# A change to a kernel

A Trainium2 kernel in Tile. Each change is traced through the code before it is run; then its result is given, and at the end why.

## The kernel

This version passes the check below. Parts that the changes do not touch are left out, as marked.

~~~python
import math
from contextlib import ExitStack
import concourse.bass as bass
import concourse.tile as tile
from concourse import mybir
from concourse.masks import make_identity, make_upper_triangular
from concourse._compat import with_exitstack
F32 = mybir.dt.float32
I32 = mybir.dt.int32
AF = mybir.ActivationFunctionType
OP = mybir.AluOpType
AX = mybir.AxisListType
PSUM = bass.MemoryType.PSUM
DRAM = bass.MemoryType.DRAM
DVE = mybir.EngineType.DVE
PE = mybir.EngineType.PE
P = 128
N = 3125
D = 256
KD = D // P
NT = 25
NP = NT * P
E = 50000
EP, EC = 125, 400
NB = 416
TB = 4
A_RBF, A_W, A_AT, A_FROM, AW = 0, 64, 65, 66, 67
B_EA, B_ONE, B_T, B_AT, B_FROM, BW = 0, 16, 17, 18, 19, 20
NEXP = 8
LOG2 = math.log(2.0)
BIG = 1.0e30
GROUP_BOUND = "a node tile's index is a sum of at most 24 comparisons"
BLOCKS = [(t, min(4, NT - t)) for t in range(0, NT, 4)]
CAP = math.ceil(1.25 * N / NEXP)
FLT_MAX = 3.4028234663852886e38
class Ctx:
    pass
def bcast(ap, n):
    return ap.rearrange("p (m o) -> p m o", o=1).to_broadcast([ap.shape[0], ap.shape[1], n])
def repeat(ap, n):
    return ap.rearrange("p (o m) -> p o m", o=1).to_broadcast([ap.shape[0], n, ap.shape[1]])
def load_rows(c, pool, src, name):
    n = src.shape[0]
    t = pool.tile([1, n], F32, name=name)
    c.nc.sync.dma_start(t, src.rearrange("(o n) -> o n", o=1))
    return t
def load_bcast(c, pool, src, name):
    n = src.shape[0]
    t = pool.tile([P, n], F32, name=name)
    c.nc.sync.dma_start(t, src.rearrange("(o n) -> o n", o=1).to_broadcast([P, n]))
    return t
def load_w(c, pool, src, name, **kw):
    k, n = src.shape
    p = min(k, P)
    t = pool.tile([p, k // p, n], F32, name=name, **kw)
    c.nc.sync.dma_start(t, src.rearrange("(c p) n -> p c n", p=p))
    return t
def load_cols(c, pool, ps, src, name):
    nc = c.nc
    flat = src if len(src.shape) == 1 else src.rearrange("e n -> (e n)")
    m = flat.shape[0] // P
    rows = pool.tile([m, P], F32, name=name + "_r")
    nc.sync.dma_start(rows, flat.rearrange("(m p) -> m p", p=P))
    pt = ps.tile([P, m], F32, name="pcols")
    nc.tensor.transpose(pt, rows, c.ident[:m, :m])
    t = pool.tile([P, m], F32, name=name)
    nc.vector.tensor_copy(t, pt)
    return t
def layernorm(c, residual):
    nc, tc = c.nc, c.tc
    with tc.tile_pool(name="ln", bufs=3) as wp, tc.tile_pool(name="ln1", bufs=1) as w1, tc.tile_pool(
        name="lnps", bufs=3, space=PSUM
    ) as pp:
        mv = w1.tile([P, NT, 2], F32, name="mv")
        for t in range(NT):
            st = wp.tile([P, 6], F32, name="st")
            nc.vector.bn_stats(st, c.x[:, t, :])
            nc.vector.bn_aggr(mv[:, t, :], st)
        rstd = w1.tile([P, NT], F32, name="rstd")
        root = nc.scalar.activation(rstd, mv[:, :, 1], AF.Sqrt, bias=c.eps[:, 0:1])
        nc.vector.reciprocal(rstd, rstd)
        for t in range(NT):
            y = wp.tile([P, D], F32, name="y")
            nc.vector.tensor_scalar(
                y, c.x[:, t, :], mv[:, t, 0:1], rstd[:, t : t + 1], op0=OP.subtract, op1=OP.mult
            )
            pt = pp.tile([P, KD, P], F32, name="pt")
            for k in range(KD):
                nc.tensor.transpose(pt[:, k, :], y[:, k * P : (k + 1) * P], c.ident)
            nc.scalar.copy(c.yT[:, :, t * P : (t + 1) * P], pt)
            if residual:
                nc.vector.tensor_add(c.x[:, t, :], c.x[:, t, :], y)
    return root
def dense(c, ps, t, w, brow=None):
    nc = c.nc
    for k in range(KD):
        nc.tensor.matmul(
            ps, c.yT[:, k, t * P : (t + 1) * P], w[:, k, :], start=(k == 0),
            stop=(k == KD - 1 and brow is None),
        )
    if brow is not None:
        nc.tensor.matmul(ps, c.ones[0:1, :], brow, start=False, stop=True)
def ssp(c, wp, out, ps, b, n):
    nc = c.nc
    a = wp.tile([P, 512], F32, name="ssp_a")
    nc.scalar.activation(a[:, :n], ps, AF.Abs, bias=b)
    nc.scalar.activation(a[:, :n], a[:, :n], AF.Exp, scale=-1.0)
    nc.scalar.activation(a[:, :n], a[:, :n], AF.Ln, bias=1.0)
    r = wp.tile([P, 512], F32, name="ssp_r")
    nc.vector.tensor_scalar(r[:, :n], ps, b, 0.0, op0=OP.add, op1=OP.max)
    nc.vector.scalar_tensor_tensor(out, r[:, :n], -LOG2, a[:, :n], op0=OP.add, op1=OP.add)
def groups_of(c, grp, b, n, engine):
    _, regs = c.nc.values_load_multi_w_load_instructions(
        grp[0:1, b : b + n], engines=[engine], min_val=0, max_val=NT - 1,
        skip_runtime_bounds_check_because=GROUP_BOUND,
    )
    return regs
def at(ap, reg):
    return ap[:, bass.ds(reg, 1), :].rearrange("p a d -> p (a d)")
def gather(c, out, table, idx):
    c.nc.gpsimd.indirect_dma_start(
        out=out, out_offset=None, in_=table, in_offset=bass.IndirectOffsetOnAxis(ap=idx, axis=0)
    )
def one_hot(c, out, to):
    c.nc.vector.tensor_scalar(out, c.iota, to, None, op0=OP.is_equal)
def edge_places(c, keep, cp, wp, pp, key, other, rec, width, grp):
    nc = c.nc
    ki = cp.tile([EP, EC], I32, name="ki")
    oi = cp.tile([EP, EC], I32, name="oi")
    nc.sync.dma_start(ki, key.rearrange("(p c) -> p c", p=EP))
    nc.sync.dma_start(oi, other.rearrange("(p c) -> p c", p=EP))
    pad = cp.tile([P, width], F32, name="pad")
# ... lines 133 to 135 left out
    rows = rec.rearrange("(t p) w -> p t w", p=P)
    for t0 in range(0, NB, NB // 4):
        nc.scalar.dma_start(rows[:, t0 : t0 + NB // 4, :], repeat(pad, NB // 4))
    ti = cp.tile([EP, EC], I32, name="ti")
    gf = cp.tile([EP, EC], F32, name="gf")
    lf = cp.tile([EP, EC], F32, name="lf")
    of = cp.tile([EP, EC], F32, name="of")
    nc.vector.tensor_single_scalar(ti, ki, 7, op=OP.logical_shift_right)
# ... lines 144 to 147 left out
    cnt = cp.tile([EP, NT], F32, name="cnt")
    for g in range(NT):
        m = wp.tile([EP, EC], F32, name="m")
        nc.vector.tensor_scalar(m, gf, float(g), None, op0=OP.is_equal)
        nc.vector.tensor_reduce(cnt[:, g : g + 1], m, AX.X, OP.add)
    tri = cp.tile([P, P], F32, name="tri")
    make_upper_triangular(nc, tri, val=1.0, diag=False)
    pre = pp.tile([EP, NT], F32, name="pre")
    nc.tensor.matmul(pre, tri[:EP, :EP], cnt, start=True, stop=True)
    tot = pp.tile([EP, NT], F32, name="tot")
    nc.tensor.matmul(tot, c.ones[:EP, :EP], cnt, start=True, stop=True)
    ni = cp.tile([EP, NT], I32, name="ni")
    nf = cp.tile([EP, NT], F32, name="nf")
    nc.vector.tensor_scalar_add(ni, tot, float(P - 1))
    nc.vector.tensor_single_scalar(ni, ni, 7, op=OP.logical_shift_right)
    nc.vector.tensor_copy(nf, ni)
    one = cp.tile([EP, EC], F32, name="one")
    nc.vector.memset(one, 1.0)
    first = cp.tile([EP, NT], F32, name="first")
    nc.vector.tensor_tensor_scan(first, one[:, :NT], nf, 0.0, op0=OP.mult, op1=OP.add)
    nc.vector.tensor_sub(first, first, nf)
    off = cp.tile([EP, NT], F32, name="off")
    nc.vector.scalar_tensor_tensor(off, first, float(P), pre, op0=OP.mult, op1=OP.add)
    nc.vector.tensor_scalar_add(off, off, -1.0)
    bi = cp.tile([1, NB], F32, name="bi")
    nc.gpsimd.iota(bi, pattern=[[1, NB]], base=0, channel_multiplier=0, allow_small_or_imprecise_dtypes=True)
    gr = cp.tile([1, NB], F32, name="gr")
# ... lines 175 to 178 left out
    pos = cp.tile([EP, EC], F32, name="pos")
    nc.vector.memset(pos, 0.0)
    for g in range(NT):
        m = wp.tile([EP, EC], F32, name="m")
        nc.vector.tensor_scalar(m, gf, float(g), None, op0=OP.is_equal)
        r = wp.tile([EP, EC], F32, name="r")
        nc.vector.tensor_tensor_scan(r, one, m, 0.0, op0=OP.mult, op1=OP.add)
        nc.vector.scalar_tensor_tensor(r, r, off[:, g : g + 1], m, op0=OP.add, op1=OP.mult)
        nc.vector.tensor_add(pos, pos, r)
    posi = keep.tile([EP, EC], I32, name="posi")
    nc.vector.tensor_copy(posi, pos)
    return posi, lf, of
def put_records(c, rec, rc, posi, group):
    nc, tc = c.nc, c.tc
    for j in range(posi.shape[1]):
        st = nc.gpsimd.indirect_dma_start(
            out=rec, out_offset=bass.IndirectOffsetOnAxis(ap=posi[:, j : j + 1], axis=0),
            in_=rc[:, j, :], in_offset=None,
        )
        tc.declare_no_dep(st.ins, group=group, reason="rows of other edges")
        tc.add_to_no_dep_group(group, st.ins)
def records_by_dst(c, I, keep):
    nc, tc = c.nc, c.tc
    CH = 8
    with tc.tile_pool(name="rb1", bufs=1) as cp, tc.tile_pool(name="rb", bufs=2) as wp, tc.tile_pool(
        name="rbps", bufs=1, space=PSUM
    ) as pp:
        posi, lf, of = edge_places(c, keep, cp, wp, pp, I["dst"], I["src"], c.rec_b, BW, c.grp_b)
# ... lines 207 to 209 left out
        atb = cp.tile([P, KD, P], F32, name="atb")
        nc.vector.tensor_copy(atb, bcast(at3, P))
        pv = pp.tile([P, P + 1], F32, name="pv")
# ... lines 213 to 216 left out
        v3 = cp.tile([P, P + 1], F32, name="v3")
        nc.vector.tensor_copy(v3, pv)
        ea128 = I["edge_attr_128"].rearrange("(p c) d -> p c d", p=EP)
        rc = keep.tile([EP, EC, BW], F32, name="rc")
# ... lines 221 to 226 left out
        for c0 in range(0, EC, CH):
            cs = slice(c0, c0 + CH)
            a3 = wp.tile([EP, CH, P], F32, name="a3")
            nc.sync.dma_start(a3, ea128[:, cs, :])
            nc.vector.tensor_mul(a3, a3, repeat(v3[:EP, :P], CH))
            tr = wp.tile([EP, CH], F32, name="tr")
# ... lines 233 to 235 left out
def l0_gnn(c, I):
    nc, tc = c.nc, c.tc
    CH = 20
    with tc.tile_pool(name="l0", bufs=1) as cp, tc.tile_pool(name="rbk", bufs=1) as bp:
# ... lines 240 to 246 left out
        with tc.tile_pool(name="ra1", bufs=1) as rp, tc.tile_pool(name="ra", bufs=2) as rw:
            wgt = rp.tile([EP, EC], F32, name="wgt")
            nc.sync.dma_start(wgt, I["edge_weight1"].rearrange("(p c) o -> p (c o)", p=EP))
            with tc.tile_pool(name="raps", bufs=1, space=PSUM) as pp:
                posi, lf, of = edge_places(c, rp, rp, rw, pp, I["src"], I["dst"], c.rec_a, AW, c.grp_a)
            root = layernorm(c, residual=True)
            with tc.tile_pool(name="l0ps0", bufs=2, space=PSUM) as pp:
                bf1 = load_cols(c, cp, pp, I["L0_gnn_bf1"], "bf1")
                bo1 = load_cols(c, cp, pp, I["L0_gnn_bo1"], "bo1")
                for t in range(NT):
                    ph = pp.tile([P, D], F32, name="ph")
                    dense(c, ph, t, w_in)
                    h = rw.tile([P, D], F32, name="h")
# ... lines 260 to 263 left out
            for c0 in range(0, EC, CH):
                cs = slice(c0, c0 + CH)
                rc = rw.tile([EP, CH, AW], F32, name="rc", bufs=3)
# ... lines 267 to 271 left out
        both = nc.scalar.preload_act_table_set("natural_log_exp_and_others")
        tc.add_manual_dep(
# ... lines 274 to 277 left out
        with tc.issue_after(both.ins), tc.tile_pool(name="l0a", bufs=1) as ap, tc.tile_pool(
            name="l0w", bufs=2
        ) as wp:
            acc = ap.tile([P, NT, D], F32, name="acc")
            nc.vector.memset(acc, 0.0)
            rows = c.rec_a.rearrange("(t p) w -> p t w", p=P)
            with tc.tile_pool(name="l0ps", bufs=2, space=PSUM) as pp:
                for b in range(0, NB, TB):
                    rb = wp.tile([P, TB, AW], F32, name="rb", bufs=4)
                    nc.sync.dma_start(rb, rows[:, b : b + TB, :])
                    idx = wp.tile([P, TB], I32, name="idx0", bufs=4)
# ... lines 289 to 291 left out
                    for j in range(TB):
                        g = wp.tile([P, D], F32, name="g0", bufs=12)
# ... lines 294 to 297 left out
                    pr = pp.tile([64, TB, P], F32, name="pr", bufs=1)
                    for j in range(TB):
                        nc.tensor.transpose(pr[:, j, :], rb[:, j, A_RBF : A_RBF + 64], c.ident)
                    rT = wp.tile([64, TB * P], F32, name="rT")
                    nc.scalar.copy(rT, pr.rearrange("p j e -> p (j e)"))
                    sT = wp.tile([P, KD, TB * P], F32, name="sT")
                    for k in range(KD):
                        p1 = pp.tile([P, TB * P], F32, name="p1")
                        nc.tensor.matmul(p1, wf1[:, 0, k * P : (k + 1) * P], rT, start=True, stop=True)
                        ssp(c, wp, sT[:, k, :], p1, bf1[:, k : k + 1], TB * P)
                    for j in range(TB):
                        p2 = pp.tile([P, D], F32, name="p2")
# ... lines 310 to 312 left out
                        msg = wp.tile([P, D], F32, name="msg0")
# ... lines 314 to 316 left out
                        oh = wp.tile([P, P], F32, name="oh0")
                        one_hot(c, oh, rb[:, j, A_AT : A_AT + 1])
                        p3 = pp.tile([P, D], F32, name="p3")
# ... lines 320 to 322 left out
            with tc.tile_pool(name="l0ps2", bufs=2, space=PSUM) as pp:
                for t0, nt in BLOCKS:
                    n = nt * P
                    mT = wp.tile([P, KD, 512], F32, name="mT")
                    for k in range(KD):
                        pt = pp.tile([P, 4, P], F32, name="ptm")
# ... lines 329 to 331 left out
                    sT = wp.tile([P, KD, 512], F32, name="sT")
                    for m in range(KD):
                        p1 = pp.tile([P, 512], F32, name="p1")
# ... lines 335 to 339 left out
                    for j in range(nt):
                        p2 = pp.tile([P, D], F32, name="p2")
# ... lines 342 to 345 left out
def logits_of(c, cp, w, brow, name):
    nc, tc = c.nc, c.tc
    lg = cp.tile([P, NT, NEXP], F32, name=name)
    with tc.tile_pool(name=name + "ps", bufs=1, space=PSUM) as pp:
        pl = pp.tile([P, NT, NEXP], F32, name="plg")
        for t in range(NT):
            dense(c, pl[:, t, :], t, w, brow)
        nc.vector.tensor_copy(lg, pl)
    return lg
def softmax8(c, cp, lg):
    nc = c.nc
    mx = cp.tile([P, NT], F32, name="mx")
    nc.vector.tensor_reduce(mx, lg, AX.X, OP.max)
    pr = cp.tile([P, NT, NEXP], F32, name="pr8")
    nc.vector.tensor_sub(pr, lg, bcast(mx, NEXP))
    nc.scalar.activation(pr, pr, AF.Exp)
    sm = cp.tile([P, NT], F32, name="sm")
    nc.vector.tensor_reduce(sm, pr, AX.X, OP.add)
    nc.vector.reciprocal(sm, sm)
    nc.vector.tensor_mul(pr, pr, bcast(sm, NEXP))
    return pr
def top8(c, cp, v):
    nc = c.nc
    mx = cp.tile([P, NT, NEXP], F32, name="top_v")
    ix = cp.tile([P, NT, NEXP], mybir.dt.uint32, name="top_i")
    for t in range(NT):
        nc.vector.max(mx[:, t, :], v[:, t, :])
        nc.vector.max_index(ix[:, t, :], mx[:, t, :], v[:, t, :])
    xf = cp.tile([P, NT, NEXP], F32, name="top_f")
    nc.vector.tensor_copy(xf, ix)
    return mx, xf
def one_hot8(c, cp, xf, r, name):
    nc = c.nc
    oh = cp.tile([P, NT, NEXP], F32, name=name)
    nc.vector.tensor_tensor(
        oh, repeat(c.iota[:, :NEXP], NT), xf[:, :, r : r + 1].to_broadcast([P, NT, NEXP]), OP.is_equal
    )
    return oh
def combine2(c, cp, xf, w0, w1):
    nc = c.nc
    comb = one_hot8(c, cp, xf, 0, "oh_a")
    ohb = one_hot8(c, cp, xf, 1, "oh_b")
    nc.vector.tensor_mul(comb, comb, bcast(w0, NEXP))
    nc.vector.tensor_mul(ohb, ohb, bcast(w1, NEXP))
    nc.vector.tensor_add(comb, comb, ohb)
    return comb
def add_biases(c, comb, b, name):
    nc, tc = c.nc, c.tc
    with tc.tile_pool(name=name, bufs=2) as wp, tc.tile_pool(name=name + "ps", bufs=2, space=PSUM) as pp:
        bt = wp.tile([NEXP, D], F32, name="bt", bufs=1)
        nc.sync.dma_start(bt, b)
        for t in range(NT):
            pt = pp.tile([NEXP, P], F32, name="pcT")
            nc.tensor.transpose(pt, comb[:, t, :], c.ident)
            cT = wp.tile([NEXP, P], F32, name="cT")
            nc.scalar.copy(cT, pt)
            pb = pp.tile([P, D], F32, name="pbT")
            nc.tensor.matmul(pb, cT, bt, start=True, stop=True)
            nc.vector.tensor_add(c.x[:, t, :], c.x[:, t, :], pb)
def hidden(c, pp, hT, w, inT, n, m, act):
    nc = c.nc
    ph = pp.tile([P, 512], F32, name="ph", bufs=3)
    kc = w.shape[1]
    for k in range(kc):
        nc.tensor.matmul(ph[:, :n], w[:, k, m * P : (m + 1) * P], inT[:, k, :], start=(k == 0), stop=(k == kc - 1))
    act(hT[:, m, :n], ph[:, :n])
def expert_out(c, pp, hT, w, t0, nt, comb, e):
    nc = c.nc
    kc = w.shape[1]
    for j in range(nt):
        po = pp.tile([P, D], F32, name="po", bufs=3)
        for k in range(kc):
            nc.tensor.matmul(po, hT[:, k, j * P : (j + 1) * P], w[:, k, :], start=(k == 0), stop=(k == kc - 1))
        xt = c.x[:, t0 + j, :]
        nc.vector.scalar_tensor_tensor(xt, po, comb[:, t0 + j, e : e + 1], xt, op0=OP.mult, op1=OP.add)
def moe(c, I, pre, comb, hid):
    nc, tc = c.nc, c.tc
    w1n, b1n, w2n, b2n = pre
    mc = hid // P
    add_biases(c, comb, I[b2n], "moeb")
    with tc.tile_pool(name="moe1", bufs=1) as cp, tc.tile_pool(name="moe", bufs=2) as wp, tc.tile_pool(
        name="moeps", bufs=2, space=PSUM
    ) as pp:
        b1 = load_cols(c, cp, pp, I[b1n], "b1c")
        for e in range(NEXP):
            w1 = load_w(c, wp, I[w1n][e], "ew1")
            w2 = load_w(c, wp, I[w2n][e], "ew2")
            for t0, nt in BLOCKS:
                n = nt * P
                hT = wp.tile([P, mc, 512], F32, name="hT")
                for m in range(mc):
                    bias = b1[:, e * mc + m : e * mc + m + 1]
                    hidden(
                        c, pp, hT, w1, c.yT[:, :, t0 * P : t0 * P + n], n, m,
                        lambda o, i, bias=bias: nc.scalar.activation(o, i, AF.Gelu, bias=bias),
                    )
                expert_out(c, pp, hT, w2, t0, nt, comb, e)
def l0_ffn(c, I):
    nc, tc = c.nc, c.tc
    layernorm(c, residual=True)
    with tc.tile_pool(name="f0", bufs=1) as cp:
        rwT = cp.tile([P, KD, NEXP], F32, name="rwT")
        with tc.tile_pool(name="f0ps", bufs=1, space=PSUM) as pp:
            rw = cp.tile([NEXP, D], F32, name="rw")
            nc.sync.dma_start(rw, I["L0_ffn_router_w"])
            for k in range(KD):
                pt = pp.tile([P, NEXP], F32, name="prw")
                nc.tensor.transpose(pt, rw[:, k * P : (k + 1) * P], c.ident[:NEXP, :NEXP])
                nc.vector.tensor_copy(rwT[:, k, :], pt)
        lg = logits_of(c, cp, rwT, None, "lg0")
        pr = softmax8(c, cp, lg)
        mx, xf = top8(c, cp, pr)
        s = cp.tile([P, NT], F32, name="s2")
        nc.vector.tensor_add(s, mx[:, :, 0], mx[:, :, 1])
        nc.vector.tensor_scalar_max(s, s, 1e-12)
        nc.vector.reciprocal(s, s)
        w0 = cp.tile([P, NT], F32, name="w0")
        w1 = cp.tile([P, NT], F32, name="w1")
        nc.vector.tensor_mul(w0, mx[:, :, 0], s)
        nc.vector.tensor_mul(w1, mx[:, :, 1], s)
        comb = combine2(c, cp, xf, w0, w1)
        moe(c, I, ("L0_ffn_w1", "L0_ffn_b1", "L0_ffn_w2", "L0_ffn_b2"), comb, D)
def running_softmax(c, wp, pp, heads, lg, grp, ohT, nm, mrun):
    nc = c.nc
    n = TB * heads
    pT = pp.tile([n, P], F32, name="plT", bufs=1)
    nc.tensor.transpose(pT, lg, c.ident)
    lT = wp.tile([n, P], F32, name="lT")
    nc.scalar.copy(lT, pT)
    per = 512 // (heads * P)
    mo = wp.tile([P, TB, heads], F32, name="mo")
    mn = wp.tile([P, TB, heads], F32, name="mn")
    tm = wp.tile([P, TB, heads], F32, name="tm")
    for j0 in range(0, TB, per):
        pb = pp.tile([P, per * heads, P], F32, name="pb")
        for j in range(j0, j0 + per):
            o = (j - j0) * heads
            nc.tensor.matmul(
                pb[:, o : o + heads, :], c.ident, repeat(nm[:, j, :], heads), start=True, stop=False
            )
            for h in range(heads):
                nc.tensor.matmul(
                    pb[:, o + h, :], c.sel[:n, j * heads + h, :], lT, start=False, stop=(h == heads - 1)
                )
        nc.vector.tensor_reduce(tm[:, j0 : j0 + per, :].rearrange("p j h -> p (j h)"), pb, AX.X, OP.max)
    pm = pp.tile([P, TB, heads], F32, name="pm", bufs=1)
    for j in range(TB):
        m = at(mrun, grp[j])
        nc.vector.tensor_copy(mo[:, j, :], m)
        nc.vector.tensor_tensor(mn[:, j, :], mo[:, j, :], tm[:, j, :], OP.max)
        nc.vector.tensor_copy(m, mn[:, j, :])
        nc.tensor.matmul(pm[:, j, :], ohT[:, j, :], mn[:, j, :], start=True, stop=True)
    sc = wp.tile([P, TB, heads], F32, name="sc")
    nc.vector.tensor_sub(sc, mo, mn)
    nc.scalar.activation(sc, sc, AF.Exp)
    p = wp.tile([P, TB, heads], F32, name="pexp")
    nc.vector.tensor_sub(p, lg.rearrange("p (j h) -> p j h", j=TB), pm)
    nc.vector.tensor_scalar_min(p, p, 0.0)
    nc.scalar.activation(p, p, AF.Exp)
    return p, sc
def edge_masks(c, wp, pp, to):
    nc = c.nc
    oh = wp.tile([P, TB, P], F32, name="oh")
    po = pp.tile([P, TB, P], F32, name="poh", bufs=1)
    for j in range(TB):
        one_hot(c, oh[:, j, :], to[:, j : j + 1])
        nc.tensor.transpose(po[:, j, :], oh[:, j, :], c.ident)
    ohT = wp.tile([P, TB, P], F32, name="ohT")
    nc.scalar.copy(ohT, po)
    nm = wp.tile([P, TB, P], F32, name="nm")
    nc.gpsimd.tensor_scalar(nm, ohT, -1.0, BIG, op0=OP.add, op1=OP.mult)
    return oh, ohT, nm
def l1_gnn(c, I):
    nc, tc = c.nc, c.tc
    H, C = 4, 64
    CW = C + 1
    HW = H * CW
    layernorm(c, residual=False)
    with tc.tile_pool(name="l1", bufs=1) as cp, tc.tile_pool(name="l1w", bufs=2) as wp:
        acc = cp.tile([P, NT, HW + 17], F32, name="acc")
        xl = cp.tile([P, NT, D], F32, name="xl")
        xr = cp.tile([P, NT, D], F32, name="xr")
        mrun = cp.tile([P, NT, H], F32, name="mrun")
# ... lines 529 to 536 left out
        bias = load_rows(c, cp, I["L1_gnn_bias"], "bias1")
        att = load_bcast(c, cp, I["L1_gnn_att"].rearrange("h c -> (h c)"), "att")
        def score(out, pe):
            s = wp.tile([P, D], F32, name="s1")
            nc.scalar.copy(s, pe)
            nc.vector.scalar_tensor_tensor(s, pe, 0.2, s, op0=OP.mult, op1=OP.max)
            nc.vector.tensor_mul(s, s, att)
            nc.vector.tensor_reduce(out, s.rearrange("p (h c) -> p h c", h=H), AX.X, OP.add)
        with tc.tile_pool(name="l1ps0", bufs=2, space=PSUM) as pp:
            for t in range(NT):
                pl = pp.tile([P, D], F32, name="pxl")
# ... lines 548 to 550 left out
                pr = pp.tile([P, D], F32, name="pxr")
                dense(c, pr, t, w_r, b_r)
                nc.scalar.copy(xr[:, t, :], pr)
        rows = c.rec_b.rearrange("(t p) w -> p t w", p=P)
        with tc.tile_pool(name="l1ps", bufs=1, space=PSUM) as pp:
            for b in range(0, NB, TB):
                bs = slice(b, b + TB)
                rb = wp.tile([P, TB, BW], F32, name="rb1", bufs=4)
# ... lines 559 to 564 left out
                g = wp.tile([P, TB, D], F32, name="g1", bufs=3)
# ... lines 566 to 568 left out
                pa = pp.tile([16, TB, P], F32, name="pea")
                for j in range(TB):
                    nc.tensor.transpose(pa[:, j, :], rb[:, j, B_EA : B_EA + 16], c.ident)
                eaT = wp.tile([16, TB, P], F32, name="eaT")
                nc.scalar.copy(eaT, pa)
                lg = wp.tile([P, TB * H], F32, name="lg1")
                for j in range(TB):
                    pe = pp.tile([P, D], F32, name="pe1", bufs=2)
# ... lines 577 to 581 left out
                msg = wp.tile([P, TB, H, CW], F32, name="msg1")
                nc.scalar.copy(msg[:, :, :, C], p)
                for j in range(TB):
# ... lines 585 to 587 left out
                    ps = pp.tile([P, HW + 17], F32, name="ps1")
# ... lines 589 to 596 left out
        lat = cp.tile([P, NT, 16], F32, name="lat")
        rcnt = cp.tile([P, NT], F32, name="rcnt")
# ... lines 599 to 603 left out
        own = cp.tile([P, NT, H], F32, name="own")
        with tc.tile_pool(name="l1ps2", bufs=2, space=PSUM) as pp:
            for t in range(NT):
                pa = pp.tile([16, P], F32, name="pla")
                nc.tensor.transpose(pa, lat[:, t, :], c.ident)
                la = wp.tile([16, P], F32, name="la")
                nc.scalar.copy(la, pa)
                pe = pp.tile([P, D], F32, name="pe2")
# ... lines 612 to 615 left out
            mn = cp.tile([P, NT, H], F32, name="mn1")
# ... lines 617 to 622 left out
            den = cp.tile([P, NT, H], F32, name="den")
# ... lines 624 to 628 left out
            for t in range(NT):
                z = wp.tile([P, H, C], F32, name="z1")
                nc.vector.tensor_mul(z, ah[:, t, :, :C], bcast(mrun[:, t, :], C))
                q = wp.tile([P, H, C], F32, name="q1")
# ... lines 633 to 636 left out
                pr = pp.tile([P, D], F32, name="pres")
# ... lines 638 to 640 left out
                ex = wp.tile([P, D], F32, name="ex1")
# ... lines 642 to 648 left out
def l1_ffn(c, I):
    nc, tc = c.nc, c.tc
    layernorm(c, residual=False)
    with tc.tile_pool(name="f1", bufs=1) as cp:
        wg = load_w(c, cp, I["L1_ffn_Wg"], "wg")
        bg = load_rows(c, cp, I["L1_ffn_bg"], "bg")
        lg = logits_of(c, cp, wg, bg, "lg1f")
        mx, xf = top8(c, cp, lg)
        ex = cp.tile([P, NT], F32, name="ex2")
        nc.vector.tensor_sub(ex, mx[:, :, 1], mx[:, :, 0])
        nc.scalar.activation(ex, ex, AF.Exp)
        w0 = cp.tile([P, NT], F32, name="w0")
        w1 = cp.tile([P, NT], F32, name="w1")
        nc.vector.tensor_scalar_add(w0, ex, 1.0)
        nc.vector.reciprocal(w0, w0)
        nc.vector.tensor_mul(w1, ex, w0)
        comb = combine2(c, cp, xf, w0, w1)
        moe(c, I, ("L1_ffn_W1", "L1_ffn_b1", "L1_ffn_W2", "L1_ffn_b2"), comb, 1024)
def aggregate(c, wp, pp, acc, table, f):
    nc = c.nc
    for b in range(0, NB, TB):
        grp = groups_of(c, c.grp_b, b, TB, DVE)
        for j in range(TB):
            g = wp.tile([P, f], F32, name=f"g2_{f}", bufs=8)
            gather(c, g, table, c.src[:, b + j : b + j + 1])
            oh = wp.tile([P, P], F32, name="oh2", bufs=3)
            one_hot(c, oh, c.dst[:, b + j : b + j + 1])
            ps = pp.tile([P, f], F32, name="pagg", bufs=4)
            nc.tensor.matmul(ps, oh, g, start=True, stop=True)
            a = at(acc, grp[j])
            nc.vector.tensor_add(a, a, ps)
def l2_gnn(c, I):
    nc, tc = c.nc, c.tc
    layernorm(c, residual=False)
    with tc.tile_pool(name="l2", bufs=1) as cp, tc.tile_pool(name="l2w", bufs=3) as wp, tc.tile_pool(
        name="l2ps", bufs=1, space=PSUM
    ) as pp:
        w1 = load_w(c, cp, I["L2_gnn_W1"], "gw1")
        w2 = load_w(c, cp, I["L2_gnn_W2"], "gw2")
        w3 = load_w(c, cp, I["L2_gnn_W3"], "gw3")
        w4 = load_w(c, cp, I["L2_gnn_W4"], "gw4")
        b1 = load_bcast(c, cp, I["L2_gnn_b1"], "gb1")
        b2 = load_bcast(c, cp, I["L2_gnn_b2"], "gb2")
        b3 = load_rows(c, cp, I["L2_gnn_b3"], "gb3")
        b4 = load_rows(c, cp, I["L2_gnn_b4"], "gb4")
        s1 = cp.tile([P, NT, 128], F32, name="s1")
        s2 = cp.tile([P, NT, 64], F32, name="s2")
        s3 = cp.tile([P, NT, 64], F32, name="s3")
        s4 = cp.tile([P, NT, 128], F32, name="s4")
        def put(table, s, t):
            nc.sync.dma_start(table[t * P : (t + 1) * P, :], s[:, t, :])
        def turned(v, f, name):
            pt = pp.tile([f, P], F32, name="ptT" + str(f), bufs=1)
            nc.tensor.transpose(pt, v, c.ident)
            vT = wp.tile([f, P], F32, name=name)
            nc.scalar.copy(vT, pt)
            return vT
        for t in range(NT):
            ps = pp.tile([P, 128], F32, name="pn", bufs=2)
# ... lines 708 to 711 left out
        for t in range(NT):
            dv = c.dinv[:, t : t + 1]
            h = wp.tile([P, 128], F32, name="h2")
# ... lines 715 to 717 left out
            ps = pp.tile([P, 128], F32, name="pn", bufs=2)
# ... lines 719 to 722 left out
        for t in range(NT):
            dv = c.dinv[:, t : t + 1]
            z = wp.tile([P, 64], F32, name="z2")
# ... lines 726 to 729 left out
        for t in range(NT):
            dv = c.dinv[:, t : t + 1]
            z = wp.tile([P, 64], F32, name="z2")
            nc.vector.tensor_scalar(z, s3[:, t, :], dv, None, op0=OP.mult)
            zT = turned(z, 64, "z2T")
            ps = pp.tile([P, 128], F32, name="pn", bufs=2)
# ... lines 736 to 740 left out
        for t in range(NT):
            h = wp.tile([P, 128], F32, name="h2")
            nc.vector.tensor_scalar(h, s4[:, t, :], c.dinv[:, t : t + 1], None, op0=OP.mult)
            hT = turned(h, 128, "h2T")
            ps = pp.tile([P, D], F32, name="pn", bufs=2)
# ... lines 746 to 748 left out
def l2_ffn(c, I):
    nc, tc = c.nc, c.tc
    layernorm(c, residual=False)
    with tc.tile_pool(name="f2", bufs=1) as cp:
# ... lines 753 to 755 left out
        comb = softmax8(c, cp, lg)
        add_biases(c, comb, I["L2_ffn_bo"], "f2b")
        with tc.tile_pool(name="f2w", bufs=2) as wp, tc.tile_pool(name="f2ps", bufs=2, space=PSUM) as pp:
            aff = []
            for i in ("1", "2"):
# ... lines 761 to 763 left out
                sc = cp.tile([P, NEXP * KD], F32, name="sc" + i)
# ... lines 765 to 767 left out
                sh = cp.tile([P, NEXP * KD], F32, name="sh" + i)
# ... lines 769 to 772 left out
            for e in range(NEXP):
# ... lines 774 to 776 left out
                for t0, nt in BLOCKS:
                    n = nt * P
                    src = c.yT[:, :, t0 * P : t0 * P + n]
                    for w, (sc, sh), name in ((w1, aff[0], "h1T"), (w2, aff[1], "h2T")):
                        hT = wp.tile([P, KD, 512], F32, name=name)
# ... lines 782 to 791 left out
def l3_gnn(c, I):
    nc, tc = c.nc, c.tc
    SW = D + 1
    layernorm(c, residual=False)
    with tc.tile_pool(name="l3", bufs=1) as cp, tc.tile_pool(name="l3w", bufs=2) as wp:
        acc = cp.tile([P, NT, SW], F32, name="acc")
        mrun = cp.tile([P, NT, 1], F32, name="mrun")
# ... lines 799 to 803 left out
        wnT = cp.tile([P, KD, D], F32, name="wnT")
        with tc.tile_pool(name="l3ps0", bufs=2, space=PSUM) as pp:
            for k in range(KD):
                pt = pp.tile([P, KD, P], F32, name="pwn")
# ... lines 808 to 810 left out
            for t in range(NT):
                ph = pp.tile([P, D], F32, name="ph3")
                dense(c, ph, t, wnT, bn)
                h = wp.tile([P, SW], F32, name="h3")
                nc.scalar.copy(h[:, :D], ph)
                q = wp.tile([P, D], F32, name="q3")
# ... lines 817 to 819 left out
        with tc.tile_pool(name="l3ps", bufs=2, space=PSUM) as pp:
            for b in range(0, NB, TB):
                grp = groups_of(c, c.grp_b, b, TB, DVE)
                g = wp.tile([P, TB, SW], F32, name="g3", bufs=3)
# ... lines 824 to 826 left out
                lg = wp.tile([P, TB], F32, name="lg3")
# ... lines 828 to 830 left out
                msg = wp.tile([P, TB, SW], F32, name="msg3")
                nc.scalar.copy(msg[:, :, D], p.rearrange("p j h -> p (j h)"))
                for j in range(TB):
                    nc.vector.tensor_scalar(msg[:, j, :D], g[:, j, :D], p[:, j, :], None, op0=OP.mult)
                    ps = pp.tile([P, SW], F32, name="ps3")
# ... lines 836 to 838 left out
        rd = cp.tile([P, NT], F32, name="rd3")
        nc.vector.tensor_scalar_add(rd, acc[:, :, D], 1e-16)
        nc.vector.reciprocal(rd, rd)
        for t in range(NT):
            o = wp.tile([P, D], F32, name="o3")
            nc.vector.tensor_scalar(o, acc[:, t, :D], rd[:, t : t + 1], 0.0, op0=OP.mult, op1=OP.max)
            nc.vector.tensor_add(c.x[:, t, :], c.x[:, t, :], o)
def l3_ffn(c, I, out):
    nc, tc = c.nc, c.tc
    HID = 1024
    MC = HID // P
    layernorm(c, residual=False)
    with tc.tile_pool(name="f3", bufs=1) as cp:
# ... lines 852 to 855 left out
        mx, xf = top8(c, cp, pr)
        oh = one_hot8(c, cp, xf, 0, "oh_a")
        real = cp.tile([P, 1], F32, name="real")
        nc.gpsimd.iota(real, pattern=[[0, 1]], base=(NT - 1) * P, channel_multiplier=1, allow_small_or_imprecise_dtypes=True)
        nc.vector.tensor_scalar(real, real, float(N), None, op0=OP.is_lt)
        nc.vector.tensor_scalar(oh[:, NT - 1, :], oh[:, NT - 1, :], real, None, op0=OP.mult)
        place = cp.tile([P, NT, NEXP], F32, name="place")
        with tc.tile_pool(name="f3ps0", bufs=1, space=PSUM) as pp:
            b1 = load_cols(c, cp, pp, I["L3_ffn_b1"], "b13")
            tri = cp.tile([P, P], F32, name="tri3")
            make_upper_triangular(nc, tri, val=1.0, diag=True)
            pc = pp.tile([P, NT, NEXP], F32, name="pc")
            nc.tensor.matmul(pc, tri, oh, start=True, stop=True)
            pt = pp.tile([P, NT, NEXP], F32, name="ptot")
            nc.tensor.matmul(pt, c.ones, oh, start=True, stop=True)
            tot = cp.tile([P, NT, NEXP], F32, name="tot3")
            nc.vector.tensor_copy(tot, pt)
            one = cp.tile([P, NT], F32, name="one3")
            nc.vector.memset(one, 1.0)
            run = cp.tile([P, NEXP, NT], F32, name="run3")
# ... lines 876 to 880 left out
        pos = cp.tile([P, NT], F32, name="pos3")
        nc.vector.tensor_reduce(pos, place, AX.X, OP.add)
        nc.vector.tensor_scalar_add(pos, pos, -1.0)
        kept = cp.tile([P, NT], F32, name="kept")
        nc.vector.tensor_scalar(kept, pos, float(CAP), None, op0=OP.is_lt)
        nc.vector.tensor_scalar(kept[:, NT - 1 :], kept[:, NT - 1 :], real, None, op0=OP.mult)
        base = cp.tile([P, NT], F32, name="base")
        nc.vector.tensor_scalar(base, xf[:, :, 0], float(CAP), None, op0=OP.mult)
        row = cp.tile([P, NT], F32, name="row")
        nc.vector.tensor_scalar(row, pos, float(CAP - 1), 0.0, op0=OP.min, op1=OP.max)
        nc.vector.tensor_add(row, row, base)
        rowi = cp.tile([P, NT], I32, name="rowi")
        nc.vector.tensor_copy(rowi, row)
        spare = cp.tile([P, NT], F32, name="spare")
        nc.gpsimd.iota(spare, pattern=[[P, NT]], base=NEXP * CAP, channel_multiplier=1, allow_small_or_imprecise_dtypes=True)
        to = cp.tile([P, NT], F32, name="to")
# ... lines 897 to 899 left out
        toi = cp.tile([P, NT], I32, name="toi")
        nc.vector.tensor_copy(toi, to)
        wt = cp.tile([P, NT], F32, name="wt")
        nc.vector.tensor_mul(wt, mx[:, :, 0], kept)
        with tc.tile_pool(name="f3w", bufs=2) as wp, tc.tile_pool(name="f3ps", bufs=2, space=PSUM) as pp:
            zero = cp.tile([P, 2 * D], F32, name="zero")
# ... lines 906 to 912 left out
            for t in range(NT):
                pt = pp.tile([P, D], F32, name="pyt")
                y = wp.tile([P, D], F32, name="y3", bufs=4)
# ... lines 916 to 925 left out
            for e in range(NEXP):
                w1 = load_w(c, wp, I["L3_ffn_w1"][e], "ew1")
                w2 = load_w(c, wp, I["L3_ffn_w2"][e], "ew2")
                b2 = wp.tile([1, D], F32, name="b23")
                nc.sync.dma_start(b2, I["L3_ffn_b2"][e : e + 1, :])
                bT = wp.tile([P, KD, CAP], F32, name="bT")
                for s, n in parts:
                    bx = wp.tile([P, D], F32, name="bx", bufs=4)
                    nc.sync.dma_start(bx[:n, :], c.buf[e * CAP + s : e * CAP + s + n, :])
                    pt = pp.tile([P, D], F32, name="pyt")
# ... lines 936 to 938 left out
                hT = wp.tile([P, MC, 512], F32, name="hT")
# ... lines 940 to 945 left out
                for s, n in parts:
                    po = pp.tile([P, D], F32, name="po")
# ... lines 948 to 950 left out
                    yo = wp.tile([P, D], F32, name="yo")
                    nc.vector.tensor_copy(yo[:n, :], po[:n, :])
                    nc.sync.dma_start(c.ybuf[e * CAP + s : e * CAP + s + n, :], yo[:n, :])
            big = cp.tile([P, 2, D], F32, name="big")
            nc.vector.memset(big[:, 0, :], 10000.0)
            nc.vector.memset(big[:, 1, :], -10000.0)
            for t in range(NT):
                v = wp.tile([P, D], F32, name="v3o", bufs=4)
# ... lines 959 to 963 left out
                m = wp.tile([P, D], I32, name="mask3")
# ... lines 965 to 974 left out
def gnn_ffn_kernel(ctx: ExitStack, tc: tile.TileContext, I, out: bass.AP):
# ... lines 976 to 978 left out
    dp = ctx.enter_context(tc.tile_pool(name="dram", bufs=1, space=DRAM))
    cp = ctx.enter_context(tc.tile_pool(name="const", bufs=1))
    c.rec_a = dp.tile([NB * P, AW], F32, name="rec_a")
    c.rec_b = dp.tile([NB * P, BW], F32, name="rec_b")
    c.tab0 = dp.tile([NP, D], F32, name="tab0")
    c.tab1 = dp.tile([NP, D], F32, name="tab1")
    c.tab2a = dp.tile([NP, 128], F32, name="tab2a")
    c.tab2b = dp.tile([NP, 64], F32, name="tab2b")
    c.tab2c = dp.tile([NP, 64], F32, name="tab2c")
    c.tab2d = dp.tile([NP, 128], F32, name="tab2d")
    c.tab3 = dp.tile([NP, D + 1], F32, name="tab3")
    c.buf = dp.tile([NEXP * CAP + NP, D], F32, name="buf")
    c.ybuf = dp.tile([NEXP * CAP, D], F32, name="ybuf")
    c.x = cp.tile([P, NT, D], F32, name="x")
    nc.gpsimd.memset(c.x[:, NT - 1, :], 0.0)
    last = (NT - 1) * P
    for t0 in range(0, NT - 1, 6):
# ... lines 996 to 999 left out
    c.ident = cp.tile([P, P], F32, name="ident")
    make_identity(nc, c.ident)
    c.iota = cp.tile([P, P], F32, name="iota")
    nc.gpsimd.iota(c.iota, pattern=[[1, P]], base=0, channel_multiplier=0, allow_small_or_imprecise_dtypes=True)
    c.ones = cp.tile([P, P], F32, name="ones")
    nc.vector.memset(c.ones, 1.0)
    c.eps = cp.tile([P, 2], F32, name="eps")
    nc.vector.memset(c.eps[:, 0:1], 1e-5)
    nc.vector.memset(c.eps[:, 1:2], 1e-3)
    c.sel = cp.tile([16, 16, P], F32, name="sel")
    nc.vector.tensor_copy(c.sel, bcast(c.ident[:16, :16], P))
    c.yT = cp.tile([P, KD, NP], F32, name="yT")
    c.grp_a = cp.tile([1, NB], I32, name="grp_a")
    c.grp_b = cp.tile([1, NB], I32, name="grp_b")
    c.src = cp.tile([P, NB], I32, name="src")
    c.dst = cp.tile([P, NB], F32, name="dst")
    c.te = cp.tile([P, NB], F32, name="te")
    c.dinv = cp.tile([P, NT], F32, name="dinv")
# ... lines 1018 to 1025 left out
def kernel(**inputs):
# ... lines 1027 to 1031 left out
    for name, value in inputs.items():
        a = _np.ascontiguousarray(value)
        arrays[f"in_{name}_dram"] = a
        args[name] = nc.dram_tensor(
            f"in_{name}_dram", a.shape, mybir.dt.from_np(a.dtype), kind="ExternalInput"
        ).ap()
    out = nc.dram_tensor("out_0_dram", (N, D), F32, kind="ExternalOutput").ap()
# ... lines 1039 to 1043 left out
~~~

## The check

Each version is built for the chip and then run in the instruction-level simulator with its race detector on. The run must end, and the outputs must be finite and agree with the reference within bounds. A version can fail by a data race, a semaphore race, a deadlock, NaN or inf, wrong values, a read of memory that it has not written, or a refusal by the build. The simulator fills memory that was never written with NaN and refuses most reads of bytes that still belong to an earlier tile. Tile gives a tile its slot at its first write; tiles of one tag take their slots in the order in which the code first writes them, while other ready work may be reordered; a deadlock over slots is found when the kernel is built. The race detector takes semaphore waits and drains, with what follows from them, as order. Queue order serves between TensorE's matmuls and transposes, except in the row-tile case below; on another engine it does not order a compute instruction's write after an earlier compute instruction's read, whatever the distance. It also counts as data races, when nothing orders them, two engines on one PSUM bank and 32-partition quadrant, reads included; two matmuls from different row tiles of one tiling mode into one bank and quadrant; and two Pool instructions in which different Q7 cores both read or both write the same 16 partitions, the cores being counted from each operand's start partition. A wait on an engine's compute instruction covers its earlier compute instructions. Most reads of SBUF or PSUM bytes last written under another tensor's name are refused, padding included.

## Change 1, to the kernel above

~~~diff
--- before.py
+++ after.py
@@ -14,6 +14,7 @@
 DRAM = bass.MemoryType.DRAM
 DVE = mybir.EngineType.DVE
 PE = mybir.EngineType.PE
+SPE = mybir.EngineType.SP
 P = 128
 N = 3125
 D = 256
@@ -27,6 +28,8 @@
 A_RBF, A_W, A_AT, A_FROM, AW = 0, 64, 65, 66, 67
 B_EA, B_ONE, B_T, B_AT, B_FROM, BW = 0, 16, 17, 18, 19, 20
 NEXP = 8
+ST = 256
+NS = (2 * N + NEXP * (ST - 1)) // ST
 LOG2 = math.log(2.0)
 BIG = 1.0e30
 GROUP_BOUND = "a node tile's index is a sum of at most 24 comparisons"
@@ -66,7 +69,7 @@
     t = pool.tile([P, m], F32, name=name)
     nc.vector.tensor_copy(t, pt)
     return t
-def layernorm(c, residual):
+def layernorm(c, residual, ys=None):
     nc, tc = c.nc, c.tc
     with tc.tile_pool(name="ln", bufs=3) as wp, tc.tile_pool(name="ln1", bufs=1) as w1, tc.tile_pool(
         name="lnps", bufs=3, space=PSUM
@@ -80,7 +83,7 @@
         root = nc.scalar.activation(rstd, mv[:, :, 1], AF.Sqrt, bias=c.eps[:, 0:1])
         nc.vector.reciprocal(rstd, rstd)
         for t in range(NT):
-            y = wp.tile([P, D], F32, name="y")
+            y = wp.tile([P, D], F32, name="y") if ys is None else ys[:, t, :]
             nc.vector.tensor_scalar(
                 y, c.x[:, t, :], mv[:, t, 0:1], rstd[:, t : t + 1], op0=OP.subtract, op1=OP.mult
             )
@@ -109,9 +112,9 @@
     r = wp.tile([P, 512], F32, name="ssp_r")
     nc.vector.tensor_scalar(r[:, :n], ps, b, 0.0, op0=OP.add, op1=OP.max)
     nc.vector.scalar_tensor_tensor(out, r[:, :n], -LOG2, a[:, :n], op0=OP.add, op1=OP.add)
-def groups_of(c, grp, b, n, engine):
+def groups_of(c, grp, b, n, engine, top=NT - 1):
     _, regs = c.nc.values_load_multi_w_load_instructions(
-        grp[0:1, b : b + n], engines=[engine], min_val=0, max_val=NT - 1,
+        grp[0:1, b : b + n], engines=[engine], min_val=0, max_val=top,
         skip_runtime_bounds_check_because=GROUP_BOUND,
     )
     return regs
@@ -381,14 +384,6 @@
         oh, repeat(c.iota[:, :NEXP], NT), xf[:, :, r : r + 1].to_broadcast([P, NT, NEXP]), OP.is_equal
     )
     return oh
-def combine2(c, cp, xf, w0, w1):
-    nc = c.nc
-    comb = one_hot8(c, cp, xf, 0, "oh_a")
-    ohb = one_hot8(c, cp, xf, 1, "oh_b")
-    nc.vector.tensor_mul(comb, comb, bcast(w0, NEXP))
-    nc.vector.tensor_mul(ohb, ohb, bcast(w1, NEXP))
-    nc.vector.tensor_add(comb, comb, ohb)
-    return comb
 def add_biases(c, comb, b, name):
     nc, tc = c.nc, c.tc
     with tc.tile_pool(name=name, bufs=2) as wp, tc.tile_pool(name=name + "ps", bufs=2, space=PSUM) as pp:
@@ -418,32 +413,144 @@
             nc.tensor.matmul(po, hT[:, k, j * P : (j + 1) * P], w[:, k, :], start=(k == 0), stop=(k == kc - 1))
         xt = c.x[:, t0 + j, :]
         nc.vector.scalar_tensor_tensor(xt, po, comb[:, t0 + j, e : e + 1], xt, op0=OP.mult, op1=OP.add)
-def moe(c, I, pre, comb, hid):
+def route(c, cp, xf):
+    nc, tc = c.nc, c.tc
+    oh = [one_hot8(c, cp, xf, r, "oh_" + "ab"[r]) for r in range(2)]
+    real = cp.tile([P, 1], F32, name="real")
+    nc.gpsimd.iota(real, pattern=[[0, 1]], base=(NT - 1) * P, channel_multiplier=1, allow_small_or_imprecise_dtypes=True)
+    nc.vector.tensor_scalar(real, real, float(N), None, op0=OP.is_lt)
+    for o in oh:
+        nc.vector.tensor_scalar(o[:, NT - 1, :], o[:, NT - 1, :], real, None, op0=OP.mult)
+    both = cp.tile([P, NT, NEXP], F32, name="both")
+    nc.vector.tensor_add(both, oh[0], oh[1])
+    place = cp.tile([P, NT, NEXP], F32, name="place")
+    tot = cp.tile([P, NT, NEXP], F32, name="rtot")
+    with tc.tile_pool(name="rtps", bufs=1, space=PSUM) as pp:
+        tri = cp.tile([P, P], F32, name="rtri")
+        make_upper_triangular(nc, tri, val=1.0, diag=True)
+        pc = pp.tile([P, NT, NEXP], F32, name="rpc")
+        nc.tensor.matmul(pc, tri, both, start=True, stop=True)
+        pt = pp.tile([P, NT, NEXP], F32, name="rpt")
+        nc.tensor.matmul(pt, c.ones, both, start=True, stop=True)
+        nc.vector.tensor_copy(tot, pt)
+        one = cp.tile([P, NT], F32, name="rone")
+        nc.vector.memset(one, 1.0)
+        run = cp.tile([P, NEXP, NT], F32, name="rrun")
+        for e in range(NEXP):
+            nc.vector.tensor_tensor_scan(run[:, e, :], one, tot[:, :, e], 0.0, op0=OP.mult, op1=OP.add)
+        nc.vector.tensor_sub(place, run.rearrange("p e t -> p t e"), tot)
+        nc.vector.tensor_add(place, place, pc)
+    ni = cp.tile([P, NEXP], I32, name="rni")
+    nf = cp.tile([P, NEXP], F32, name="rnf")
+    nc.vector.tensor_scalar_add(ni, run[:, :, NT - 1], float(ST - 1))
+    nc.vector.tensor_single_scalar(ni, ni, ST.bit_length() - 1, op=OP.logical_shift_right)
+    nc.vector.tensor_copy(nf, ni)
+    first = cp.tile([P, NEXP], F32, name="rfirst")
+    nc.vector.tensor_tensor_scan(first, one[:, :NEXP], nf, 0.0, op0=OP.mult, op1=OP.add)
+    nc.vector.tensor_sub(first, first, nf)
+    bi = cp.tile([1, NS], F32, name="rbi")
+    nc.gpsimd.iota(bi, pattern=[[1, NS]], base=0, channel_multiplier=0, allow_small_or_imprecise_dtypes=True)
+    ex = cp.tile([1, NS], F32, name="rex")
+    nc.vector.memset(ex, 0.0)
+    for e in range(1, NEXP):
+        nc.vector.scalar_tensor_tensor(ex, bi, first[0:1, e : e + 1], ex, op0=OP.is_ge, op1=OP.add)
+    exi = cp.tile([1, NS], I32, name="rexi")
+    nc.vector.tensor_copy(exi, ex)
+    base = cp.tile([P, NEXP], F32, name="rbase")
+    nc.vector.tensor_scalar(base, first, float(ST), -1.0, op0=OP.mult, op1=OP.add)
+    nc.vector.tensor_add(
+        place, place, base.rearrange("p (o e) -> p o e", o=1).to_broadcast([P, NT, NEXP])
+    )
+    spare = cp.tile([P, 2], F32, name="rspare")
+    nc.gpsimd.iota(spare, pattern=[[P, 2]], base=NS * ST, channel_multiplier=1, allow_small_or_imprecise_dtypes=True)
+    rows, to = [], []
+    for r in range(2):
+        sel = cp.tile([P, NT, NEXP], F32, name="rsel")
+        nc.vector.tensor_mul(sel, place, oh[r])
+        row = cp.tile([P, NT], F32, name=f"rrow{r}")
+        nc.vector.tensor_reduce(row, sel, AX.X, OP.add)
+        ri = cp.tile([P, NT], I32, name=f"rri{r}")
+        nc.vector.tensor_copy(ri, row)
+        last = cp.tile([P, 1], F32, name=f"rlast{r}")
+        sp = spare[:, r : r + 1]
+        nc.vector.tensor_sub(last, row[:, NT - 1 :], sp)
+        nc.vector.scalar_tensor_tensor(last, last, real, sp, op0=OP.mult, op1=OP.add)
+        ti = cp.tile([P, NT], I32, name=f"rti{r}")
+        nc.vector.tensor_copy(ti, ri)
+        nc.vector.tensor_copy(ti[:, NT - 1 :], last)
+        rows.append(ri)
+        to.append(ti)
+    return rows, to, exi
+def moe(c, I, pre, xf, w0, w1, ys, hid):
     nc, tc = c.nc, c.tc
     w1n, b1n, w2n, b2n = pre
     mc = hid // P
-    add_biases(c, comb, I[b2n], "moeb")
-    with tc.tile_pool(name="moe1", bufs=1) as cp, tc.tile_pool(name="moe", bufs=2) as wp, tc.tile_pool(
-        name="moeps", bufs=2, space=PSUM
-    ) as pp:
-        b1 = load_cols(c, cp, pp, I[b1n], "b1c")
-        for e in range(NEXP):
-            w1 = load_w(c, wp, I[w1n][e], "ew1")
-            w2 = load_w(c, wp, I[w2n][e], "ew2")
-            for t0, nt in BLOCKS:
-                n = nt * P
-                hT = wp.tile([P, mc, 512], F32, name="hT")
+    SR = ST // P
+    with tc.tile_pool(name="moe1", bufs=1) as cp:
+        rows, to, exi = route(c, cp, xf)
+        for t in range(NT):
+            for r in range(2):
+                st = nc.gpsimd.indirect_dma_start(
+                    out=c.tbuf, out_offset=bass.IndirectOffsetOnAxis(ap=to[r][:, t : t + 1], axis=0),
+                    in_=ys[:, t, :], in_offset=None,
+                )
+                tc.declare_no_dep(st.ins, group=pre[0], reason="rows of other entries")
+                tc.add_to_no_dep_group(pre[0], st.ins)
+        with tc.tile_pool(name="moeps0", bufs=1, space=PSUM) as pp:
+            b1 = load_cols(c, cp, pp, I[b1n], "b1c")
+        with tc.tile_pool(name="moe", bufs=2) as wp, tc.tile_pool(name="moeps", bufs=2, space=PSUM) as pp:
+            for b in range(NS):
+                (es,) = groups_of(c, exi, b, 1, SPE, NEXP - 1)
+                (ev,) = groups_of(c, exi, b, 1, DVE, NEXP - 1)
+                wa = wp.tile([P, KD, hid], F32, name="ew1")
+                wb = wp.tile([P, mc, D], F32, name="ew2")
+                b2 = wp.tile([P, D], F32, name="eb2")
+                nc.sync.dma_start(
+                    wa, I[w1n][bass.ds(es, 1)].rearrange("o (c p) n -> p (o c) n", p=P)
+                )
+                nc.sync.dma_start(
+                    wb, I[w2n][bass.ds(es, 1)].rearrange("o (c p) n -> p (o c) n", p=P)
+                )
+                nc.sync.dma_start(b2, I[b2n][bass.ds(es, 1)].to_broadcast([P, D]))
+                bc = wp.tile([P, mc], F32, name="eb1")
+                nc.vector.tensor_copy(bc, at(b1.rearrange("p (e m) -> p e m", m=mc), ev))
+                bT = wp.tile([P, KD, ST], F32, name="bT")
+                for s in range(SR):
+                    bx = wp.tile([P, D], F32, name="bx", bufs=4)
+                    r0 = b * ST + s * P
+                    nc.sync.dma_start(bx, c.tbuf[r0 : r0 + P, :])
+                    pt = pp.tile([P, KD, P], F32, name="pbx", bufs=2)
+                    for k in range(KD):
+                        nc.tensor.transpose(pt[:, k, :], bx[:, k * P : (k + 1) * P], c.ident)
+                    nc.vector.tensor_copy(bT[:, :, s * P : (s + 1) * P], pt)
+                hT = wp.tile([P, mc, ST], F32, name="hT")
                 for m in range(mc):
-                    bias = b1[:, e * mc + m : e * mc + m + 1]
                     hidden(
-                        c, pp, hT, w1, c.yT[:, :, t0 * P : t0 * P + n], n, m,
-                        lambda o, i, bias=bias: nc.scalar.activation(o, i, AF.Gelu, bias=bias),
+                        c, pp, hT, wa, bT, ST, m,
+                        lambda o, i, m=m, bc=bc: nc.scalar.activation(o, i, AF.Gelu, bias=bc[:, m : m + 1]),
                     )
-                expert_out(c, pp, hT, w2, t0, nt, comb, e)
+                for s in range(SR):
+                    po = pp.tile([P, D], F32, name="po", bufs=3)
+                    for m in range(mc):
+                        nc.tensor.matmul(po, hT[:, m, s * P : (s + 1) * P], wb[:, m, :], start=(m == 0), stop=(m == mc - 1))
+                    yo = wp.tile([P, D], F32, name="yo", bufs=4)
+                    nc.vector.tensor_add(yo, po, b2)
+                    r0 = b * ST + s * P
+                    nc.sync.dma_start(c.obuf[r0 : r0 + P, :], yo)
+            for t in range(NT):
+                for ri, w in zip(rows, (w0, w1)):
+                    v = wp.tile([P, D], F32, name="vr", bufs=8)
+                    gather(c, v, c.obuf, ri[:, t : t + 1])
+                    xt = c.x[:, t, :]
+                    nc.vector.scalar_tensor_tensor(xt, v, w[:, t : t + 1], xt, op0=OP.mult, op1=OP.add)
 def l0_ffn(c, I):
     nc, tc = c.nc, c.tc
-    layernorm(c, residual=True)
     with tc.tile_pool(name="f0", bufs=1) as cp:
+        zero = cp.tile([P, D], F32, name="zero0")
+        nc.gpsimd.memset(zero, 0.0)
+        nc.scalar.dma_start(c.tbuf.rearrange("(t p) d -> p t d", p=P), repeat(zero, NS * ST // P + 2))
+        ys = cp.tile([P, NT, D], F32, name="ys")
+        layernorm(c, residual=True, ys=ys)
         rwT = cp.tile([P, KD, NEXP], F32, name="rwT")
         with tc.tile_pool(name="f0ps", bufs=1, space=PSUM) as pp:
             rw = cp.tile([NEXP, D], F32, name="rw")
@@ -463,8 +570,7 @@
         w1 = cp.tile([P, NT], F32, name="w1")
         nc.vector.tensor_mul(w0, mx[:, :, 0], s)
         nc.vector.tensor_mul(w1, mx[:, :, 1], s)
-        comb = combine2(c, cp, xf, w0, w1)
-        moe(c, I, ("L0_ffn_w1", "L0_ffn_b1", "L0_ffn_w2", "L0_ffn_b2"), comb, D)
+        moe(c, I, ("L0_ffn_w1", "L0_ffn_b1", "L0_ffn_w2", "L0_ffn_b2"), xf, w0, w1, ys, D)
 def running_softmax(c, wp, pp, heads, lg, grp, ohT, nm, mrun):
     nc = c.nc
     n = TB * heads
@@ -648,8 +754,9 @@
         nc.vector.reciprocal(c.dinv, c.dinv)
 def l1_ffn(c, I):
     nc, tc = c.nc, c.tc
-    layernorm(c, residual=False)
     with tc.tile_pool(name="f1", bufs=1) as cp:
+        ys = cp.tile([P, NT, D], F32, name="ys")
+        layernorm(c, residual=False, ys=ys)
         wg = load_w(c, cp, I["L1_ffn_Wg"], "wg")
         bg = load_rows(c, cp, I["L1_ffn_bg"], "bg")
         lg = logits_of(c, cp, wg, bg, "lg1f")
@@ -662,8 +769,7 @@
         nc.vector.tensor_scalar_add(w0, ex, 1.0)
         nc.vector.reciprocal(w0, w0)
         nc.vector.tensor_mul(w1, ex, w0)
-        comb = combine2(c, cp, xf, w0, w1)
-        moe(c, I, ("L1_ffn_W1", "L1_ffn_b1", "L1_ffn_W2", "L1_ffn_b2"), comb, 1024)
+        moe(c, I, ("L1_ffn_W1", "L1_ffn_b1", "L1_ffn_W2", "L1_ffn_b2"), xf, w0, w1, ys, 1024)
 def aggregate(c, wp, pp, acc, table, f):
     nc = c.nc
     for b in range(0, NB, TB):
@@ -987,6 +1093,8 @@
     c.tab2c = dp.tile([NP, 64], F32, name="tab2c")
     c.tab2d = dp.tile([NP, 128], F32, name="tab2d")
     c.tab3 = dp.tile([NP, D + 1], F32, name="tab3")
+    c.tbuf = dp.tile([NS * ST + 2 * P, D], F32, name="tbuf")
+    c.obuf = dp.tile([NS * ST, D], F32, name="obuf")
     c.buf = dp.tile([NEXP * CAP + NP, D], F32, name="buf")
     c.ybuf = dp.tile([NEXP * CAP, D], F32, name="ybuf")
     c.x = cp.tile([P, NT, D], F32, name="x")
~~~

### Trace

**Step 1. Hunks in order.**
- `SPE`, `ST = 256`, `NS`: new constants. NS = (6250 + 8·255)//256 = 8290//256 = 32.
- `layernorm(..., ys=None)`: `y` may be a slice of a caller's tile instead of tag "y".
- `groups_of(..., top)`: register bound, here 7.
- `combine2` removed.
- `route`: new SBUF tiles, two PSUM tiles `rpc`, `rpt`, and index tiles `rri0/1`, `rti0/1`, `rexi`.
- `moe` rewritten: scatters to `c.tbuf`, 32 blocks with SP and DVE registers, stores to `c.obuf`, gathers back. PSUM tags pbx, ph, po.
- `l0_ffn`: zeroes `tbuf`, allocates `ys`. `l1_ffn`: allocates `ys`, no zeroing.
- DRAM tiles: `tbuf` of 8448 rows, `obuf` of 8192 rows.

**Step 2. Is 32 blocks enough?** Expert e with n_e entries takes ceil(n_e/256) blocks. The sum is at most (Σn_e + 8·255)/256 = 8290/256, which as an integer is at most 32. Entries are 2·3125 = 6250, since `real` masks nodes 3125 to 3199. Enough in every routing.

**Step 3. The places.** `both` counts an entry per node and expert. `tri` with `diag=True` makes `pc` the inclusive count over partitions, as in l3. `run - tot` is the exclusive count over tiles. So `place` begins at 1. `base` = first·256 − 1 brings it to first·256 + rank from 0.

`ni` = total + 255, shifted by `ST.bit_length() - 1` = 9 − 1 = 8, hence ceil(n/256). The shift runs on I32. The scan minus `nf` gives the exclusive prefix. With totals 700, 0, 300: ni = 3, 0, 2 and first = 0, 3, 3, 5. All values are integers far below 2^24, where VectorE's fp32 arithmetic is exact by the Trainium skill's vector page.

For block b, `ex` counts e ≥ 1 with b ≥ first[e]. b = 0 gives 0; b = 3 counts e = 1 and 2, giving 2, the nonempty one; b = 31 gives at most 7. The bound 7 holds.

**Step 4. Do two scatters share a row?** Real entries have distinct places if a node's two experts differ. For `t` = 24, `last = (row - sp)*real + sp`: with real = 1 it returns row exactly, with real = 0 it is 8192 + p for r = 0 and 8320 + p for r = 1. The last is 8447, the last row of `tbuf`. No row repeats. Padding nodes have zero one-hots, so `ri` is 0 for them and the gather reads row 0 of `obuf`, which block 0 writes. A padding node's logits do not matter, because `real` clears both one-hots.

**Step 5. Is every `tbuf` row written before `bx` reads it?** In l0 the view `(t p) d -> p t d` has t = 66, and `repeat(zero, NS * ST // P + 2)` is [128, 66, 256]. All 8448 rows get zero. That is 8448 runs over 16 engines, 528 each, well under the 65,535 limit. Scatters overwrite some rows. In l1 the unwritten rows hold l0's finite data under the same name, and their outputs are never gathered for a real node. `obuf` is stored in full: b = 0 covers rows 0–255, b = 15 rows 3840–4095, b = 31 rows 7936–8191.

**Step 6. Does the no-dep group drop a needed order?** `declare_no_dep(st.ins, group=pre[0])` followed by `add_to_no_dep_group(pre[0], st.ins)` concerns edges among members. The zero DMA, the `bx` loads and the l0 members (group "L0_ffn_w1") are not members of "L1_ffn_W1". For l1 against l0's `bx` loads there is also a chain: l0 `bx` load, transpose, matmul, `yo`, `obuf` store, gather, `x` update, l1 layernorm, `ys`, scatter. So every l1 scatter follows every l0 load. For l0, zero DMA to scatters and scatters to `bx` have the tracked DRAM-tile edges. `obuf` stores of l1 likewise come after l0's gathers through `x`.

**Step 7. PSUM.** `rtps` has two tiles of 800 bytes, two banks, closed before `moeps0`. `moeps`: pbx 2, ph 3, po 3, eight banks exactly; `moeps0` with `pcols` closes first, and the `layernorm` and logits pools are closed too. No ninth bank. `hidden` writes `ph[:, :256]`, [128,256], inside one bank. `pt` is [128,2,128], 1 KiB. po's two or eight matmuls open with start at m = 0 and nothing else shares its bank. `tensor_add(yo, po, b2)` has one PSUM input, within VectorE's limit.

**Step 8. SBUF.** Printed const tiles come to about 69 KB. In l1: f1 about 29 KB with `ys` 25600; moe1 about 9 KB; moe: ew1 16384, ew2 16384, hT 16384, bT 4096, bx 4096, yo 4096, vr 8192, eb2 2048, about 72 KB. The sum is near 179 KB against about 208 KB usable. The margin is wide, though a few const lines (partly left out: gnn_ffn_kernel) are not visible.

**Step 9. Slots.** `rsel` has one slot and two tiles: r = 1's `tensor_mul` waits for r = 0's `tensor_reduce`, which needs nothing later. `bx`, `yo` have four slots, two tiles a block; b = 2 reuses slots of b = 0, released by transposes and stores of b = 0. ew1 and ew2 of b = 2 wait for b = 0's matmuls, which need only b = 0's loads. `vr` cycles over eight, released by the add into `x`. No cycle.

**Step 10. Dynamic weight loads.** `I[w1n][bass.ds(es, 1)]` is [1, 256, hid]; `(c p)` gives c = 2, stride 128·hid, and 2·128·hid equals the stride of `o`, so `(o c)` merges. For w2, c = mc with stride 128·256 and mc·128·256 is again the expert stride. Shapes match `wa` [128,2,hid] and `wb` [128,mc,256]. `b2` broadcasts [1,256] to 128 partitions as `load_bcast` does. SP issues plain HWDGE DMAs without a cast. Does the register load work on SP, and does the register pressure of 32 loads fit? The code asks the same loader for DVE over 104 trips of four; the Trainium skill does not say how many registers SP has. This stays a small doubt.

`at(b1..., ev)` yields columns e·mc to e·mc + mc − 1, matching the order of `load_cols`: 16 columns in l0, 64 in l1.

**Step 11. Engine legality and values.** Every VectorE operand starts at partition 0, so none mixes quadrants. Pool's memset and iotas touch only SBUF from partition 0. `ys` rows are written before the scatter and before `x += y` reads them. Bias `b2` is added once per expert and weighted by w0, w1, equal to the removed `add_biases` sum. `add_biases` remains for l2_ffn; a hidden user of `combine2` (partly left out: l2_ffn, l3_ffn) cannot be seen, though the printed `softmax8` there needs none.

**Step 12. Weighing.** No fault follows from the printed lines. The riskiest access is the group of unordered scatters into `tbuf`; unique places and the two spare ranges of step 4 close it. Residual doubt lies with the SP register loads. The forecast is that the version passes.

Verdict before the run: it passes the check (chance of passing: 77 in 100).

### Result

The version passed the check. It also gave the right result on a Trainium2 chip.

## Why change 1 passed

A near version produced NaN or inf:

~~~text
NonfiniteError: tbuf_69 has 22272 nan elements, 67.96875%
~~~

From that version to this one:

~~~diff
--- before.py
+++ after.py
@@ -547,4 +547,7 @@
     nc, tc = c.nc, c.tc
     with tc.tile_pool(name="f0", bufs=1) as cp:
+        zero = cp.tile([P, D], F32, name="zero0")
+        nc.gpsimd.memset(zero, 0.0)
+        nc.scalar.dma_start(c.tbuf.rearrange("(t p) d -> p t d", p=P), repeat(zero, NS * ST // P + 2))
         ys = cp.tile([P, NT, D], F32, name="ys")
         layernorm(c, residual=True, ys=ys)
~~~

`moe` always runs NS = 32 blocks of ST = 256 rows and loads all 8192 through `nc.sync.dma_start(bx, c.tbuf[r0 : r0 + P, :])`. The scatters fill only 2·3125 = 6250 of them; the 150 padding entries go to the spare rows from 8192 on. So 1942 rows, the tails of each expert's blocks and any unused blocks, have no other writer in the first layer. `nc.scalar.dma_start(c.tbuf.rearrange("(t p) d -> p t d", p=P), repeat(zero, NS * ST // P + 2))` writes all 66·128 = 8448 rows beforehand.

The near version lacks exactly the tile `zero`, its memset and that DMA. Its message counts 22272 NaN elements at 67.96875%, so 32768 elements were read: 128 rows of 256, the shape of one `bx` load. 22272/256 = 87 rows were unwritten and 41 written; likely a load across the end of an expert's entries, though the message names no instruction. The deciding rule is the check's: memory never written holds NaN.

`l1_ffn` needs no second fill, because the rows it does not write keep finite data from `l0_ffn` under the same name `tbuf`. Every gather index points at an entry's own row, or at row 0 for padding nodes, so the outputs of the filler rows reach no real node.

The trace in hindsight. The forecast was right. Step 5 decided it: it counted the zero fill as 8448 rows, before the scatters, and saw that the second layer inherits finite rows. The near version's run confirms that place. Step 12 ranked the unordered scatters as riskiest, while the fill was where the near version broke; step 4's distinct rows still hold. The result settles step 8's hidden const lines, step 10's doubt about register loads on SP, and step 11's about a hidden user of `combine2`. Step 6's tracked edges from the fill to the scatters and from the scatters to the `bx` loads were assumed of Tile; the race detector's silence supports them for this build.

To carry over. When a dense pass becomes a scatter into fixed-size padded blocks that are read whole, count the rows that no entry reaches and find the write that covers them before the first block load. For a buffer used by two layers, check also what the second layer inherits.
